# Expert phase with three up-projection banks, reassigned PSUM banks, and router, node-product and layer-norm work moved between stages

A Trainium2 kernel in raw Bass, reviewed for correctness before it was run.

## The reference

~~~python
import numpy as np
import jax
import jax.numpy as jnp
def _softmax(x, axis=-1):
    return jax.nn.softmax(x, axis=axis)
def _gelu(x):
    return jax.nn.gelu(x, approximate=True)
def _silu(x):
    return jax.nn.silu(x)
def _sigmoid(x):
    return jax.nn.sigmoid(x)
def _layernorm(x, axis=-1, eps=1e-05):
    m = jnp.mean(x, axis=axis, keepdims=True)
    v = jnp.var(x, axis=axis, keepdims=True)
    return (x - m) / jnp.sqrt(v + eps)
def _scatter_add(tgt, idx, src, axis=0):
    return tgt.at[idx].add(src)
def _segment_sum(src, seg, n):
    return jax.ops.segment_sum(src, seg, n)
kernel_name = 'mk_adj_ffn_d1_adj_r2_c25afa'
def setup_inputs(seed: int=0):
    np.random.seed(seed)
    _w = jnp.asarray
    def _rec_inputs():
        import jax
        import jax.numpy as jnp
        _gk = jax.random.key(seed)
        x = 7.22e-05 + 1 * jax.random.normal(jax.random.fold_in(_gk, 1), (16, 512, 128), jnp.float32)
        _a = jax.random.bernoulli(jax.random.fold_in(_gk, 2), 0.00390625, (512, 512))
        _a = jnp.logical_or(_a, jnp.swapaxes(_a, -1, -2))
        _a = jnp.logical_or(_a, jnp.eye(512, dtype=bool))
        _af = _a.astype(jnp.float32)
        _af = _af * jax.random.uniform(jax.random.fold_in(_gk, 3), (512, 512), jnp.float32, 0.05, 0.000976562)
        adj = _af
        return (x, adj)
    x, adj = _rec_inputs()
    def _L0_gnn_setup():
        import jax, jax.numpy as jnp
        import numpy as np
        N_STEPS = 8
        SPATIAL_SCALE = 1.0
        key = jax.random.key(seed)
        ks = jax.random.split(key, 6)
        B, N, D = (32, 512, 128)
        x = jax.random.normal(ks[0], (B, N, D), dtype=jnp.float32)
        adj_mx = jax.random.uniform(ks[1], (N, N), dtype=jnp.float32) / N
        alpha_train = jnp.ones((N,), dtype=jnp.float32)
        w = jnp.eye(D, dtype=jnp.float32) + 0.01 * jax.random.normal(ks[2], (D, D), dtype=jnp.float32)
        d = jax.random.uniform(ks[3], (D,), dtype=jnp.float32)
        fc_in_w = jax.random.normal(ks[4], (D, D), dtype=jnp.float32) * (1.0 / np.sqrt(D))
        fc_in_b = jnp.zeros((D,), dtype=jnp.float32)
        return {'x': x, 'adj_mx': adj_mx, 'alpha_train': alpha_train, 'w': w, 'd': d, 'fc_in_w': fc_in_w, 'fc_in_b': fc_in_b, 'vt': 0}
    _L0_gnn_all = _L0_gnn_setup()
    _L0_gnn_in = {k: v for k, v in _L0_gnn_all.items() if k in ('alpha_train', 'w', 'd', 'fc_in_w', 'fc_in_b')}
    del _L0_gnn_all
    def _L0_ffn_setup():
        import jax, jax.numpy as jnp
        import numpy as np
        NUM_EXPERTS = 8
        TOP_K = 2
        B, S, D = (8, 4096, 128)
        def _moe(tokens, router_w, w1, b1, w2, b2):
            N = tokens.shape[0]
            E = router_w.shape[0]
            logits = tokens.astype(jnp.float32) @ router_w.astype(jnp.float32).T
            probs = jax.nn.softmax(logits, axis=-1)
            rw, re = jax.lax.top_k(probs, TOP_K)
            if TOP_K > 1:
                rw = rw / jnp.maximum(rw.sum(-1, keepdims=True), 1e-12)
            rw = rw.astype(tokens.dtype)
            combine = jnp.zeros((N, E), tokens.dtype).at[jnp.arange(N)[:, None], re].set(rw)
            out = tokens
            for e in range(E):
                h = jax.nn.gelu(tokens @ w1[e] + b1[e], approximate=False)
                y = h @ w2[e] + b2[e]
                out = out + combine[:, e:e + 1] * y
            return out
        key = jax.random.key(seed)
        ks = jax.random.split(key, 4)
        scale = 1.0 / np.sqrt(D).astype(np.float32)
        return {'input_embeddings': jax.random.normal(ks[0], (B, S, D), jnp.float32), 'router_w': jax.random.normal(ks[1], (NUM_EXPERTS, D), jnp.float32) * scale, 'w1': jax.random.normal(ks[2], (NUM_EXPERTS, D, D), jnp.float32) * scale, 'b1': jnp.zeros((NUM_EXPERTS, D), jnp.float32), 'w2': jax.random.normal(ks[3], (NUM_EXPERTS, D, D), jnp.float32) * scale, 'b2': jnp.zeros((NUM_EXPERTS, D), jnp.float32)}
    _L0_ffn_all = _L0_ffn_setup()
    _L0_ffn_in = {k: v for k, v in _L0_ffn_all.items() if k in ('router_w', 'w1', 'b1', 'w2', 'b2')}
    del _L0_ffn_all
    return {'x': x, 'adj': adj, 'L0_gnn_alpha_train': _L0_gnn_in['alpha_train'], 'L0_gnn_w': _L0_gnn_in['w'], 'L0_gnn_d': _L0_gnn_in['d'], 'L0_gnn_fc_in_w': _L0_gnn_in['fc_in_w'], 'L0_gnn_fc_in_b': _L0_gnn_in['fc_in_b'], 'L0_ffn_router_w': _L0_ffn_in['router_w'], 'L0_ffn_w1': _L0_ffn_in['w1'], 'L0_ffn_b1': _L0_ffn_in['b1'], 'L0_ffn_w2': _L0_ffn_in['w2'], 'L0_ffn_b2': _L0_ffn_in['b2']}
def reference(x, adj, L0_gnn_alpha_train, L0_gnn_w, L0_gnn_d, L0_gnn_fc_in_w, L0_gnn_fc_in_b, L0_ffn_router_w, L0_ffn_w1, L0_ffn_b1, L0_ffn_w2, L0_ffn_b2):
    import jax
    import jax.numpy as jnp
    def _L0_gnn_ref(x, adj_mx, alpha_train, w, d, fc_in_w, fc_in_b, vt):
        import jax, jax.numpy as jnp
        import numpy as np
        N_STEPS = 8
        SPATIAL_SCALE = 1.0
        x0 = jax.lax.stop_gradient(x)
        h = jnp.einsum('bnd,ed->bne', x, fc_in_w) + fc_in_b
        alph = jax.nn.sigmoid(alpha_train)[:, None]
        d_clamped = jnp.clip(d, 0.0, 1.0)
        w_eff = w * d_clamped @ w.T
        dt = jnp.float32(SPATIAL_SCALE / N_STEPS)
        def euler_step(h, _):
            ax = jnp.einsum('nm,bmd->bnd', adj_mx, h)
            f = alph * 0.5 * (ax - h) + h @ w_eff - h + x0
            return (h + dt * f, None)
        h, _ = jax.lax.scan(euler_step, h, None, length=N_STEPS)
        return h
    def _L0_ffn_ref(input_embeddings, router_w, w1, b1, w2, b2):
        import jax, jax.numpy as jnp
        import numpy as np
        NUM_EXPERTS = 8
        TOP_K = 2
        B, S, D = (8, 4096, 128)
        def _moe(tokens, router_w, w1, b1, w2, b2):
            N = tokens.shape[0]
            E = router_w.shape[0]
            logits = tokens.astype(jnp.float32) @ router_w.astype(jnp.float32).T
            probs = jax.nn.softmax(logits, axis=-1)
            rw, re = jax.lax.top_k(probs, TOP_K)
            if TOP_K > 1:
                rw = rw / jnp.maximum(rw.sum(-1, keepdims=True), 1e-12)
            rw = rw.astype(tokens.dtype)
            combine = jnp.zeros((N, E), tokens.dtype).at[jnp.arange(N)[:, None], re].set(rw)
            out = tokens
            for e in range(E):
                h = jax.nn.gelu(tokens @ w1[e] + b1[e], approximate=False)
                y = h @ w2[e] + b2[e]
                out = out + combine[:, e:e + 1] * y
            return out
        b, s, d = input_embeddings.shape
        tokens = input_embeddings.reshape(b * s, d)
        return _moe(tokens, router_w, w1, b1, w2, b2).reshape(b, s, d)
    x = x + _L0_gnn_ref(_layernorm(x, axis=-1), adj, L0_gnn_alpha_train, L0_gnn_w, L0_gnn_d, L0_gnn_fc_in_w, L0_gnn_fc_in_b, 0)
    x = x + _L0_ffn_ref(_layernorm(x, axis=-1), L0_ffn_router_w, L0_ffn_w1, L0_ffn_b1, L0_ffn_w2, L0_ffn_b2)
    return x
_drawn_inputs = setup_inputs
def setup_inputs(seed=0):
    import zlib
    import numpy as np
    out = dict(_drawn_inputs(seed))
    spreads = {'L0_gnn_alpha_train': (1.0, 0.6),
     'L0_gnn_fc_in_b': (0.0, 0.1),
     'L0_ffn_b1': (0.0, 0.446),
     'L0_ffn_b2': (0.0, 0.307)}
    factors = {'adj': 3.03}
    for name, (base, spread) in spreads.items():
        noise = np.random.default_rng([zlib.crc32(name.encode()), seed]).standard_normal(out[name].shape)
        drawn = base * np.exp(spread * noise) if base else spread * noise
        out[name] = jnp.asarray(drawn.astype(out[name].dtype))
    for name, factor in factors.items():
        out[name] = (out[name] * factor).astype(out[name].dtype)
    return out
~~~

## The kernel before

This version passed the check below.

Parts that the change does not touch are left out, as marked.

~~~python
import concourse.bass as bass
from concourse import mybir
from contextlib import ExitStack
from math import comb as binomial
FP32 = mybir.dt.float32
F32R = mybir.dt.float32r
I32 = mybir.dt.int32
ALU = mybir.AluOpType
ACT = mybir.ActivationFunctionType
AX = mybir.AxisListType
P = 128
STEPS = 8
DT = 1.0 / STEPS
EPS = 1e-5
BABY = 3
LAG = 4
SPLIT_DVE = 4
RING = 5
def build(nc, x, adj, alpha, w, d, fc_w, fc_b, router_w, w1, b1, w2, b2, comb_rows, out):
    B, N, D = x.shape
    E = router_w.shape[0]
    NT = N // P
    GB = 2
    GROUPS = B // GB
    T = NT * GB
    ITEMS = GB * E
    W = GB * D
    C = 2 * E
    V = 5 * E
    K = STEPS + 1
    assert D == P and K == BABY * BABY and N == 512
    ctx = ExitStack()
    with ctx:
        def sb(name, shape, dt=FP32):
            return ctx.enter_context(nc.sbuf_tensor(name, shape, dt))
        def sem(name):
            return ctx.enter_context(nc.semaphore(name))
# ... lines 38 to 47 left out
        LT = sb("LT", [P, BABY, 2, NT, N], F32R)
        M = sb("M", [P, 2, BABY, BABY, D], F32R)
# ... lines 50 to 61 left out
        GT = sb("GT", [P, GB, BABY, 2, N], F32R)
        y1s = GT[:, 1].rearrange("p i s n -> p (i s n)")[:, 0:2 * T * D] \
            .rearrange("p (s t b c) -> p s t b c", s=2, t=NT, b=GB)
        Q = sb("Q", [P, BABY, NT, GB, D])
# ... lines 66 to 70 left out
        SK = scr[:, 0]
# ... lines 72 to 85 left out
        work = sb("work", [P, 5, N])
        hid = work[:, 0:2]
        scaled = work[:, 2:5]
        Lnat = work[:, 0:4]
# ... lines 90 to 101 left out
        bank = [ctx.enter_context(nc.psum_tensor(f"bank{i}", [P, 512], FP32)) for i in range(8)]
# ... lines 103 to 125 left out
        x0_hi, x0_lo = sem("x0_hi"), sem("x0_lo")
        x0t_mm, x0t_hi, x0t_lo = sem("x0t_mm"), sem("x0t_hi"), sem("x0t_lo")
        gt_mm, gt_hi, gt_lo = sem("gt_mm"), sem("gt_hi"), sem("gt_lo")
        q_mm, q_ready = sem("q_mm"), sem("q_ready")
        y2_hi, y2_lo = sem("y2_hi"), sem("y2_lo")
        y1_mm, y1_add = sem("y1_mm"), sem("y1_add")
        y1_hi, y1_lo = sem("y1_hi"), sem("y1_lo")
        xq_ready = sem("xq_ready")
        h8_mm, x1_add = sem("h8_mm"), sem("x1_add")
        z_ready, res_ready = sem("z_ready"), sem("res_ready")
        zt_mm, zt_hi, zt_lo = sem("zt_mm"), sem("zt_hi"), sem("zt_lo")
        zt_moved = sem("zt_moved")
        lg_mm, rt_own, rt_pre, rt_exp, comb_ready = (sem(n) for n in ("lg_mm", "rt_own", "rt_pre", "rt_exp", "comb_ready"))
        ct_mm, ct_copied, ct_high = sem("ct_mm"), sem("ct_copied"), sem("ct_high")
        comb_stored = sem("comb_stored")
        rep_in = [sem(f"rep_in{k}") for k in range(2 * GB)]
        up_mm, gelu_done, sc_ready = sem("up_mm"), sem("gelu_done"), sem("sc_ready")
        sc_hi, down_mm = sem("sc_hi"), sem("down_mm")
        sc_lo_pool, sc_lo_dve = sem("sc_lo_pool"), sem("sc_lo_dve")
        yt_copied, ot_mm = sem("yt_copied"), sem("ot_mm")
        out_add = sem("out_add")
        out_stored = sem("out_stored")
        LN_OWN = T + 2
        RT_OWN = 23
        GT_BANK = [2, 3, 0, 1]
        Y1_BANK = [2, 3, 0, 1]
        H8_BANK = [4, 5, 6, 7]
        Z_ITEM = 11
        UP_BANK, SUM_BANK = [4, 5], [0, 1]
        X0_BANK, X0_SETUP = [0, 4], [6, 7]
        CREP_BANK, FR_BANK = [1, 2, 3], [2, 0, 7]
        ZT_BANK, OT_BANK, LG_BANK, CT_BANK = [6, 7], [2, 3], 6, 7
        x_v = x.rearrange("(g b) (t p) c -> g b p t c", b=GB, p=P)
        out_v = out.rearrange("(g b) (t p) c -> g b p t c", b=GB, p=P)
        def of_group(v, g, b):
            return v[bass.ds(g, 1), b, :, :, :].rearrange("o p t c -> p (o t) c")
        def q_tile(i):
            return (i // 2) % GB, 2 * (i // 4) + i % 2
        def zt_part(s, b):
            return zT_next[:, s, :] if b == GB - 1 else zT[:, s, b, :]
        def low_of_dve(i):
            return i % SPLIT_DVE == SPLIT_DVE - 1
        def wait_low(engine, h, i):
            if low_of_dve(i):
                engine.wait_ge(sc_lo_dve, ITEMS // SPLIT_DVE * h + i // SPLIT_DVE + 1)
            else:
                engine.wait_ge(sc_lo_pool, (ITEMS - ITEMS // SPLIT_DVE) * h + i + 1 - i // SPLIT_DVE)
        block = ctx.enter_context(nc.Block())
        @block.sync
        def _(sp):
            sp.sem_inc(out_add, 1)
            sp.sem_inc(out_stored, 1)
            sp.dma_start(rows[A_COL:A_COL + NT, :], alpha.rearrange("(t p) -> t p", p=P)).then_inc(alpha_in, 16)
# ... lines 179 to 185 left out
            def store(h):
                for b in range(GB):
                    sp.wait_ge(out_add, 1 + GB * h + b + 1)
                    sp.dma_start(of_group(out_v, h, b), outs[:, b, :, :]).then_inc(out_stored, 16)
            load_x(0)
# ... lines 191 to 196 left out
            for b in range(GB):
                for k in range(4):
                    r = b * V + k * E
                    sp.dma_start(b2_raw[r:r + E, k // 2, b, :], b2).then_inc(b2_in, 16)
            def replicate(h, k, count, b, e):
                first = rep(b * E + e)
                dst = bass.AP(first.tensor, first.offset, [list(first.ap[0]), [N, count], [1, N]])
                src = comb_rows[bass.ds(h, 1), b, e:e + count, :].rearrange("o e n -> (o e) n").partition_broadcast(P)
                sp.dma_start(dst, src).then_inc(rep_in[k], 16)
            def expert_weights(h, g=None):
                sp.wait_ge(ct_copied, h + 1)
                for b in range(GB):
                    sp.dma_start(comb_rows[bass.ds(h, 1), b, :, :].rearrange("o e n -> (o e) n"),
                                 comb_out[b * V + 4 * E:(b + 1) * V, :]).then_inc(comb_stored, 16)
                if g is not None:
                    sp.wait_ge(q_ready, T * g + T)
                else:
                    sp.wait_ge(sc_ready, ITEMS * h)
                sp.wait_ge(comb_stored, 32 * h + 32)
                replicate(h, 0, 6, 0, 0)
                if g is not None:
                    sp.wait_ge(y1_add, NT * g + NT)
                replicate(h, 1, 2, 0, 6)
                if g is not None:
                    sp.wait_ge(h8_mm, NT * g + NT)
                replicate(h, 2, 6, 1, 0)
                replicate(h, 3, 2, 1, 6)
            next_x(1)
            next_x(2)
            with sp.Fori(1, GROUPS - 2) as g:
                expert_weights(g - 1, g)
                next_x(g + 2)
                store(g - 1)
            for g in range(GROUPS - 2, GROUPS):
                expert_weights(g - 1, g)
                store(g - 1)
# ... lines 233 to 236 left out
        def _(pool):
# ... lines 238 to 254 left out
            def item_low(h, i):
                pool.wait_ge(sc_hi, ITEMS * h + i + 1)
                nc.gpsimd.tensor_tensor(scs[:, i % RING, 1, :], scaled[:, i % 3, :],
                                        scs[:, i % RING, 0, :].bitcast(FP32), ALU.subtract).then_inc(sc_lo_pool, 1)
            def residual(h):
                pool.wait_ge(z_ready, h + 1)
                pool.wait_ge(out_add, 1 + GB * h)
                nc.gpsimd.tensor_tensor(res, x1, z, ALU.add).then_inc(res_ready, 1)
            inverse_root(0, 0)
            pool.wait_ge(lnat_hi, 1)
            nc.gpsimd.tensor_tensor(Lns[:, 1], Lnat, Lns[:, 0].bitcast(FP32), ALU.subtract).then_inc(lnat_lo, 1)
            for k in range(2):
                pool.wait_ge(wsp_hi, k + 1)
                nc.gpsimd.tensor_tensor((w1s, w2s)[k][:, 1], w12_raw[:, k],
                                        (w1s, w2s)[k][:, 0].bitcast(FP32), ALU.subtract).then_inc(wsp_lo, 1)
            def iteration(g, first=False, final=False):
                if not first:
                    residual(g - 1)
                if not final:
                    inverse_root(0, g + 1)
                pool.wait_ge(xg_copied, g + 1)
                pool.wait_ge(q_ready, T * g + T)
                nc.gpsimd.tensor_tensor(Q[:, 0], Q[:, 0], xg[:, :, :, :], ALU.add).then_inc(xq_ready, 1)
                if not final:
                    low_x0(g + 1)
                if first:
                    inverse_root(1, g)
                else:
                    for i in range(ITEMS):
                        if not low_of_dve(i):
                            item_low(g - 1, i)
# ... lines 286 to 296 left out
        def _(act):
# ... lines 298 to 310 left out
            def copy_x(g):
# ... lines 312 to 314 left out
                high(xg[:, :, :, :], xn[:, :, :, :]).then_inc(xg_copied, 1)
            def high_x0t(g, banks=X0_BANK):
                for b in range(GB):
                    act.wait_ge(x0t_mm, GB * g + b + 1)
                    high(GT[:, b, 0, 0, :], bank[banks[b]][:, :]).then_inc(x0t_hi, 1)
            def high_gt(g, k, turn):
                act.wait_ge(gt_mm, 2 * GB * g + turn + 1)
                high(GT[:, k // 2, 1 + k % 2, 0, :], bank[GT_BANK[k]][:, :]).then_inc(gt_hi, 1)
# ... lines 323 to 336 left out
            copy_x(0)
            high_gt(0, 0, 0)
            high_gt(0, 2, 1)
            high_x0t(0, X0_SETUP)
            high_lt(1)
            act.wait_ge(w12_in, 32)
            high(w1s[:, 0], w12_raw[:, 0]).then_inc(wsp_hi, 1)
            high(w2s[:, 0], w12_raw[:, 1]).then_inc(wsp_hi, 1)
            high_gt(0, 1, 2)
            high_gt(0, 3, 3)
            act.wait_ge(m_sum, BABY)
            high(M[:, 0], SK.rearrange("p (j i) c -> p j i c", i=BABY)).then_inc(m_hi, 1)
            high_lt(2)
            def copy_sum(h, b):
                act.wait_ge(down_mm, ITEMS * h + E * (b + 1))
                if b:
                    act.wait_ge(ot_mm, GB * h + b)
                high(yT[:, :], bank[SUM_BANK[b]][:, :]).then_inc(yt_copied, 1)
            def high_z(g, b):
                act.wait_ge(zt_mm, GB * g + b + 1)
                high(zt_part(0, b), bank[ZT_BANK[b]][:, :]).then_inc(zt_hi, 1)
            def route_exp(h):
                act.wait_ge(rt_pre, h + 1)
# ... lines 360 to 363 left out
            def copy_comb(h):
                act.wait_ge(ct_mm, h + 1)
                if not (isinstance(h, int) and h == 0):
                    act.wait_ge(comb_stored, 32 * h)
                high(comb_out[:, :], bank[CT_BANK][0:GB * V, :]).then_inc(ct_copied, 1)
                high(combT[:, :], bank[CT_BANK][0:GB * V, :]).then_inc(ct_high, 1)
            def item_high(h, i):
                act.wait_ge(sc_ready, ITEMS * h + i + 1)
                if i >= RING:
                    act.wait_ge(down_mm, ITEMS * h + i - RING + 1)
                high(scs[:, i % RING, 0, :], scaled[:, i % 3, :]).then_inc(sc_hi, 1)
            def experts(h, g=None, more=False):
                for i in range(ITEMS):
                    act.wait_ge(up_mm, ITEMS * h + i + 1)
                    if i >= 2:
                        act.wait_ge(sc_ready, ITEMS * h + i - 1)
                    e = i % E
                    nc.scalar.activation(hid[:, i % 2, :], bank[UP_BANK[i % 2]][:, :], ACT.Gelu,
                                         bias=cols[:, B1_COL + e:B1_COL + e + 1]).then_inc(gelu_done, 1)
                    if i >= 1:
                        item_high(h, i - 1)
                    if i == Z_ITEM and g is not None:
                        high_z(g, 0)
                    if i == E + LAG:
                        copy_sum(h, 0)
                    if i == E + LAG + 1 and g is not None:
                        high_z(g, 1)
                item_high(h, ITEMS - 1)
                if more:
                    high_x0t(g + 1)
                copy_sum(h, 1)
            def iteration(g, first=False, final=False):
                if not first:
                    move_zt(g - 1)
                    high_gt(g, 2, 2)
                    high_gt(g, 3, 3)
                for p in range(2):
                    act.wait_ge(q_ready, T * g + NT * (p + 1))
                    high(y2s[:, 0, 2 * p:2 * p + 2], Q[:, 2, 2 * p:2 * p + 2]).then_inc(y2_hi, 1)
                    if p == 0 and not first:
                        copy_comb(g - 1)
                if not final:
                    high_x0(g + 1)
                for t in range(NT):
                    act.wait_ge(y1_add, NT * g + t + 1)
                    high(y1s[:, 0, t], y1[:, t]).then_inc(y1_hi, 1)
                if not final:
                    copy_x(g + 1)
                if first:
                    high_x0t(g + 1)
                    for k in range(2):
                        high_gt(g + 1, k, k)
                    for b in range(GB):
                        high_z(g, b)
                    route_exp(g)
                else:
                    experts(g - 1, g, not final)
                    if not final:
                        high_gt(g + 1, 0, 0)
                    route_exp(g)
                    if not final:
                        high_gt(g + 1, 1, 1)
            iteration(0, first=True)
            with act.Fori(1, GROUPS - 1) as g:
                iteration(g)
            iteration(GROUPS - 1, final=True)
            move_zt(GROUPS - 1)
            copy_comb(GROUPS - 1)
            experts(GROUPS - 1)
        @block.vector
        def _(dve):
            v = nc.vector
            def low(dst, src, hi):
                return v.tensor_tensor(dst, src, hi.bitcast(FP32), ALU.subtract)
            def ln_stats(n, g, src, t):
                v.bn_stats(bn[:, n, t, :], src[:, t // GB, t % GB, :]).then_inc(ln_own[n], 1)
            def ln_var(n, g):
                mean_e, mean_o = bn[:, n, :, 1], bn[:, n, :, 4]
                dve.wait_ge(ln_own[n], LN_OWN * g + T)
# ... lines 443 to 446 left out
                v.tensor_tensor(mv[:, n, 1, :], mv[:, n, 1, :], mv[:, n, 1, :], ALU.mult)
                v.tensor_scalar(mv[:, n, 0, :], mv[:, n, 0, :], 0.5, None, ALU.mult)
                v.tensor_scalar(mv[:, n, 2, :], mv[:, n, 2, :], 1.0 / D, EPS, ALU.mult, ALU.add).then_inc(ln_own[n], 1)
                dve.wait_ge(ln_own[n], LN_OWN * g + T + 2)
# ... lines 451 to 455 left out
            def norm_x_stats(g, b):
                dve.wait_ge(x_in[b], 16 * g + 16)
                for t in range(NT):
                    ln_stats(0, g, xn, t * GB + b)
            def norm_x_scale(g, part, parts):
                if part == 0:
                    dve.wait_ge(ln_rstd[0], g + 1)
# ... lines 463 to 471 left out
            def low_lt(k, tiles=range(NT)):
                for a in tiles:
                    dve.wait_ge(lt_hi, NT * k + a + 1)
                    low(LT[:, k, 1, a, :], bank[4 + a][:, :], LT[:, k, 0, a, :]).then_inc(lt_lo, 1)
            def low_x0t(g, b, banks=X0_BANK):
                dve.wait_ge(x0t_hi, GB * g + b + 1)
                low(GT[:, b, 0, 1, :], bank[banks[b]][:, :], GT[:, b, 0, 0, :]).then_inc(x0t_lo, 1)
            def low_gt(g, k, turn):
                dve.wait_ge(gt_hi, 2 * GB * g + turn + 1)
                low(GT[:, k // 2, 1 + k % 2, 1, :], bank[GT_BANK[k]][:, :],
# ... lines 482 to 493 left out
            step(v.reciprocal(node[:, 2, :], node[:, 1, :]))
            v.tensor_scalar(node[:, 3, :], node[:, 2, :], DT * 0.5, None, ALU.mult).then_inc(node_ready, 1)
            step(v.tensor_scalar(node[:, 0, :], node[:, 2, :], -DT * 0.5, 1.0 - DT, ALU.mult, ALU.add))
            norm_x_stats(0, 1)
# ... lines 498 to 508 left out
            v.tensor_copy(wT[:, 0, :], bank[1][:, 0:P])
            v.tensor_scalar(wT[:, 1, :], bank[1][:, 0:P], dclip[:, :], None, ALU.mult).then_inc(wt_ready, 1)
            norm_x_scale(0, 0, 1)
            low_lt(0, [0])
# ... lines 513 to 517 left out
            dve.wait_ge(weff_mm, 1)
            v.tensor_scalar(Rp[:, 0, :], bank[1][:, P:2 * P], DT, None, ALU.mult).then_inc(pow_ready, 1)
            v.tensor_scalar(ident_dt[:, :], ident[:, :], DT, None, ALU.mult)
            power_out(1, 2, 1, bank[3])
# ... lines 522 to 589 left out
            def route(h):
# ... lines 591 to 594 left out
                def largest(prob, k):
# ... lines 596 to 600 left out
                    ]
                lg = bank[LG_BANK][:, 0:T * C].rearrange("p (t s e) -> p t e s", s=2, e=E)
                before_exp = [
                    lambda: v.tensor_reduce(rt[:, 2], lg, AX.X, ALU.add),
                    lambda: v.tensor_reduce(rm[:, 0, :], rt[:, 2], AX.X, ALU.max),
                ]
                after_exp = [
# ... lines 608 to 617 left out
                    lambda: v.tensor_tensor(rm[:, 5, :], rm[:, 3, :], rm[:, 4, :], ALU.add),
                    lambda: v.tensor_scalar(rm[:, 6, :], rm[:, 5, :], 1e-12, None, ALU.max),
                    lambda: v.reciprocal(rm[:, 7, :], rm[:, 6, :]),
                    lambda: v.tensor_tensor(rt[:, 5], rt[:, 3], rt[:, 0], ALU.mult),
# ... lines 622 to 643 left out
                return start, go_on
            def low_z(g, b):
                dve.wait_ge(zt_hi, GB * g + b + 1)
                low(zt_part(1, b), bank[ZT_BANK[b]][:, :], zt_part(0, b)).then_inc(zt_lo, 1)
            def add_out(h, b):
                dve.wait_ge(ot_mm, GB * h + b + 1)
                dve.wait_ge(res_ready, h + 1)
                dve.wait_ge(out_stored, 1 + 32 * h)
                v.tensor_tensor(outs[:, b, :, :], bank[OT_BANK[b]][:, :].rearrange("p (t c) -> p t c", c=D),
                                res[:, :, b, :], ALU.add).then_inc(out_add, 1)
            def scale_item(h, i):
                dve.wait_ge(gelu_done, ITEMS * h + i + 1)
                if i % E in (0, 6):
                    dve.wait_ge(rep_in[2 * (i // E) + (i % E) // 6], 16 * h + 16)
                if i >= 3:
                    wait_low(dve, h, i - 3)
                v.tensor_tensor(scaled[:, i % 3, :], hid[:, i % 2, :], rep(i),
                                ALU.mult).then_inc(sc_ready, 1)
            def item_low(h, i):
                dve.wait_ge(sc_hi, ITEMS * h + i + 1)
                low(scs[:, i % RING, 1, :], scaled[:, i % 3, :], scs[:, i % RING, 0, :]).then_inc(sc_lo_dve, 1)
            def norm_x1(g, part):
                if part < 2:
                    if part == 0:
                        dve.wait_ge(x1_add, NT * g + NT)
                    for t in range(4 * part, 4 * part + 4):
                        ln_stats(1, g, x1, t)
                elif part == 2:
                    ln_var(1, g)
                elif 5 <= part < 9:
                    if part == 5:
# ... lines 675 to 677 left out
                    if part == 8:
                        last.then_inc(z_ready, 1)
            def experts(h, g=None, more=False):
                for i in range(ITEMS):
                    scale_item(h, i)
                    if i >= 1 and low_of_dve(i - 1):
                        item_low(h, i - 1)
                    if g is not None:
                        norm_x1(g, i)
                    if i == Z_ITEM and g is not None:
                        low_z(g, 0)
                    if i == E + 5:
                        add_out(h, 0)
                    if i == E + 6 and g is not None:
                        low_z(g, 1)
                if low_of_dve(ITEMS - 1):
                    item_low(h, ITEMS - 1)
                if more:
                    for b in range(GB):
                        low_x0t(g + 1, b)
                    low_gt(g + 1, 0, 0)
                add_out(h, 1)
                if g is not None:
                    route_start, route_on = route(g)
                    route_start()
                    route_on(0)
                if more:
                    low_gt(g + 1, 1, 1)
            def iteration(g, first=False, final=False):
                _, route_on = route(g - 1)
                if not first:
                    route_on(1)
                if not final:
                    for b in range(GB):
                        norm_x_stats(g + 1, b)
                    ln_var(0, g + 1)
                if not first:
                    low_gt(g, 2, 2)
                    route_on(2)
                    route_on(3)
                    low_gt(g, 3, 3)
                def low_y2(p):
                    dve.wait_ge(y2_hi, 2 * g + p + 1)
                    low(y2s[:, 1, 2 * p:2 * p + 2], Q[:, 2, 2 * p:2 * p + 2],
                        y2s[:, 0, 2 * p:2 * p + 2]).then_inc(y2_lo, 1)
                if first:
                    dve.wait_ge(wsp_lo, 2)
                else:
                    dve.wait_ge(res_ready, g)
                for i in range(T):
                    b, t = q_tile(i)
                    dve.wait_ge(q_mm, T * g + i + 1)
                    src = bank[GT_BANK[i % 4]][:, 0:BABY * D].rearrange("p (j c) -> p j c", c=D)
                    v.tensor_tensor(Q[:, :, t, b, :], src, bias[:, t], ALU.add).then_inc(q_ready, 1)
                    if not final and 2 <= i < 6:
                        norm_x_scale(g + 1, i - 2, 4)
                    if i == T - 3:
                        low_y2(0)
                low_y2(1)
                def low_y1(t):
                    dve.wait_ge(y1_hi, NT * g + t + 1)
                    low(y1s[:, 1, t], y1[:, t], y1s[:, 0, t]).then_inc(y1_lo, 1)
                for t in range(NT):
                    dve.wait_ge(y1_mm, NT * g + t + 1)
                    if t == 0:
# ... lines 743 to 749 left out
                for t in range(NT):
                    dve.wait_ge(h8_mm, NT * g + t + 1)
                    v.tensor_tensor(x1[:, t], bank[H8_BANK[t]][:, 0:W].rearrange("p (b c) -> p b c", c=D),
                                    Q[:, 0, t], ALU.add).then_inc(x1_add, 1)
                    if first:
                        dve.wait_ge(x1_add, NT * g + t + 1)
                        for tb in (2 * t, 2 * t + 1):
                            ln_stats(1, g, x1, tb)
                if first:
                    norm_x1(g, 2)
                    for b in range(GB):
                        low_x0t(g + 1, b)
                    for part in range(5, 9):
                        norm_x1(g, part)
                    for k in range(2):
                        low_gt(g + 1, k, k)
                    for b in range(GB):
                        low_z(g, b)
                    route_start, route_on = route(g)
                    route_start()
                    route_on(0)
                else:
                    experts(g - 1, g, not final)
            iteration(0, first=True)
            with dve.Fori(1, GROUPS - 1) as g:
                iteration(g)
            iteration(GROUPS - 1, final=True)
            _, route_on = route(GROUPS - 1)
            for part in range(1, 4):
                route_on(part)
            experts(GROUPS - 1)
        @block.tensor
        def _(pe):
            def mm3(dst, wh, wl, xh, xl, start, stop):
                pe.matmul(dst, wh, xh, start=start, stop=False)
                pe.matmul(dst, wh, xl, start=False, stop=False)
                return pe.matmul(dst, wl, xh, start=False, stop=stop)
            def nodes_product_tile(k, t):
                b, pw = k // 2, k % 2
                last = mm3(bank[GT_BANK[k]][:, :], x0s[:, 0, t, b, :], x0s[:, 1, t, b, :],
                           LT[:, pw, 0, t, :], LT[:, pw, 1, t, :], t == 0, t == NT - 1)
                if t == NT - 1:
                    last.then_inc(gt_mm, 1)
            def nodes_product(k):
                for t in range(NT):
                    nodes_product_tile(k, t)
            def transpose_x0(b, banks=X0_BANK):
                for t in range(NT):
                    last = pe.transpose(bank[banks[b]][:, t * P:(t + 1) * P], x0[:, t, b, :], ident[:, :])
# ... lines 799 to 806 left out
            def power_tile(k, a):
                for t in range(NT):
                    c = slice(a * P, (a + 1) * P)
                    last = mm3(bank[4 + a][:, :], Lns[:, 0, t, c], Lns[:, 1, t, c],
                               LT[:, k - 1, 0, t, :], LT[:, k - 1, 1, t, :], t == 0, t == NT - 1)
                last.then_inc(lt_mm, 1)
# ... lines 813 to 815 left out
            R = NT + E + 2 + E
# ... lines 817 to 833 left out
            pe.wait_ge(x0_lo, GB)
            nodes_product(2)
            pe.wait_ge(pow_ready, 2)
            pe.matmul(bank[3][:, 0:2 * P], Rp[:, 1, :], Rp[:, 0:2, :], start=True, stop=True).then_inc(pow_mm, 1)
# ... lines 838 to 846 left out
            for c in range(BABY):
                times_powers(bank[CREP_BANK[c]], cols[:, FB_COL:FB_COL + 1].to_broadcast([P, P]), c).then_inc(crep_mm, 1)
            pe.wait_ge(x0t_lo, GB)
            power_tile(1, 2)
            power_tile(1, 3)
# ... lines 852 to 859 left out
            for t in range(NT):
                for m in range(NT):
                    for s in range(2):
                        last = pe.matmul(bank[0][:, BABY * D + 2 * t:BABY * D + 2 * t + 2],
                                         LT[:, 0, s, m, t * P:(t + 1) * P], ones_v[:, m, :],
                                         start=(m == 0 and s == 0), stop=(m == NT - 1 and s == 1))
            last.then_inc(v2_mm, 1)
            pe.wait_ge(lt_lo, 2 * NT)
            pe.wait_ge(crep_ready, BABY)
            nodes_product(1)
            nodes_product(3)
            feature_powers(2)
            for a in range(NT):
# ... lines 873 to 875 left out
            def horner(src, banks, done, ready, parts):
                for tiles, count in parts:
                    pe.wait_ge(ready, count)
                    for t in range(NT):
                        yield tiles, t
                        for m in tiles:
                            c = slice(t * P, (t + 1) * P)
                            last = mm3(bank[banks[t]][:, 0:W], LT[:, 2, 0, m, c], LT[:, 2, 1, m, c],
                                       src[:, 0, m], src[:, 1, m], m == 0, m == NT - 1)
                        if tiles[-1] == NT - 1:
                            last.then_inc(done, 1)
            def logits(h):
                pe.wait_ge(zt_lo, GB * h + GB)
                for t in range(T):
                    for s in range(2):
                        c = slice((t // GB) * P, (t // GB + 1) * P)
                        last = pe.matmul(bank[LG_BANK][:, t * C:(t + 1) * C], zt_part(s, t % GB)[:, c], rts[:, :],
                                         start=(s == 0), stop=(s == 1))
                last.then_inc(lg_mm, 1)
            def transpose_comb(h):
                pe.wait_ge(comb_ready, h + 1)
                for t in range(NT):
                    last = pe.transpose(bank[CT_BANK][0:GB * V, t * P:(t + 1) * P],
                                        cc[:, t * GB:(t + 1) * GB, :, :].rearrange("p b k e -> p (b k e)"), ident[:, :])
                last.then_inc(ct_mm, 1)
            def transpose_z(g, b):
                pe.wait_ge(z_ready, g + 1)
                for t in range(NT):
                    last = pe.transpose(bank[ZT_BANK[b]][:, t * P:(t + 1) * P], z[:, t, b, :], ident[:, :])
                last.then_inc(zt_mm, 1)
            def transpose_out(h, b):
                pe.wait_ge(yt_copied, GB * h + b + 1)
                for t in range(NT):
                    last = pe.transpose(bank[OT_BANK[b]][:, t * P:(t + 1) * P], yT[:, t * P:(t + 1) * P], ident[:, :])
                last.then_inc(ot_mm, 1)
            def experts(h, g=None, more=False):
                for s in range(ITEMS + LAG):
                    if s < ITEMS:
                        b, e = s // E, s % E
                        if s >= 2:
                            pe.wait_ge(gelu_done, ITEMS * h + s - 1)
                        elif g is not None:
                            pe.wait_ge(x1_add, NT * g + s + 1)
                        if s == E:
                            pe.wait_ge(zt_moved, h + 1)
                        mm3(bank[UP_BANK[s % 2]][:, :], w1s[:, 0, e, :], w1s[:, 1, e, :],
                            zT[:, 0, b, :], zT[:, 1, b, :], True, True).then_inc(up_mm, 1)
                        if e == LAG - 1:
                            pe.matmul(bank[SUM_BANK[b]][:, :], b2s[:, b, :], combT[:, :], start=True, stop=False)
                    if s == Z_ITEM and g is not None:
                        transpose_z(g, 0)
                    if s == Z_ITEM + 1 and g is not None:
                        transpose_z(g, 1)
                    if s == ITEMS - 1 and g is not None:
                        logits(g)
                    if s == ITEMS and more:
                        pe.wait_ge(x0_ready, g + 2)
                        transpose_x0(0)
                    if s == ITEMS + 1 and more:
                        pe.wait_ge(gelu_done, ITEMS * h + ITEMS - 1)
                        transpose_x0(1)
                    i = s - LAG
                    if i >= 0:
                        b, e = i // E, i % E
                        wait_low(pe, h, i)
                        mm3(bank[SUM_BANK[b]][:, :], w2s[:, 0, e, :], w2s[:, 1, e, :],
                            scs[:, i % RING, 0, :], scs[:, i % RING, 1, :], False, e == E - 1).then_inc(down_mm, 1)
                    if s == E + LAG + 1:
                        transpose_out(h, 0)
                if more:
                    pe.wait_ge(x0_lo, GB * (g + 1) + GB)
                    pe.wait_ge(out_add, 1 + GB * h + 1)
                    nodes_product(0)
                transpose_out(h, 1)
                if more:
                    pe.wait_ge(out_add, 1 + GB * h + GB)
                    nodes_product(1)
            def iteration(g, first=False, final=False):
                if not first:
                    pe.wait_ge(x0t_lo, GB * g + GB)
                    nodes_product(2)
                    nodes_product(3)
                else:
                    pe.wait_ge(m_lo, 1)
                for i in range(T):
                    b, t = q_tile(i)
                    if i in (0, 2):
                        pe.wait_ge(gt_lo, 2 * GB * g + (2 * GB if first else 2 * b + 2))
                    if i >= 4:
                        pe.wait_ge(q_ready, T * g + i - 3)
                    dst = bank[GT_BANK[i % 4]][:, 0:BABY * D]
                    c = slice(t * P, (t + 1) * P)
                    for k in range(BABY):
                        last = mm3(dst, GT[:, b, k, 0, c], GT[:, b, k, 1, c], M[:, 0, :, k, :], M[:, 1, :, k, :],
                                   k == 0, k == BABY - 1)
                    last.then_inc(q_mm, 1)
                    if i == NT - 1 and not first:
                        transpose_comb(g - 1)
                if first:
# ... lines 975 to 978 left out
                        pe.wait_ge(q_ready, T * g + NT + t + 1)
                if not first:
                    pe.wait_ge(ct_high, g)
                for _ in horner(y1s, H8_BANK, h8_mm, y1_lo,
                                [((0,), NT * g + 1), ((1,), NT * g + 2), ((2, 3), NT * g + 4)]):
                    pass
                if first:
                    pe.wait_ge(x0_ready, g + 2)
                    transpose_x0(0)
                    pe.wait_ge(x1_add, NT * g + 1)
                    transpose_x0(1)
                    pe.wait_ge(x0_lo, GB * (g + 2))
                    nodes_product(0)
                    nodes_product(1)
                    for b in range(GB):
                        transpose_z(g, b)
                    logits(g)
                else:
                    experts(g - 1, g, not final)
            iteration(0, first=True)
            with pe.Fori(1, GROUPS - 1) as g:
                iteration(g)
            iteration(GROUPS - 1, final=True)
            transpose_comb(GROUPS - 1)
            pe.wait_ge(ct_high, GROUPS)
            experts(GROUPS - 1)
_INS = ['x', 'adj', 'L0_gnn_alpha_train', 'L0_gnn_w', 'L0_gnn_d', 'L0_gnn_fc_in_w', 'L0_gnn_fc_in_b',
        'L0_ffn_router_w', 'L0_ffn_w1', 'L0_ffn_b1', 'L0_ffn_w2', 'L0_ffn_b2']
def kernel(**inputs):
# ... lines 1008 to 1013 left out
    for name in _INS:
        a = _np.ascontiguousarray(inputs[name])
        arrays[f"in_{name}_dram"] = a
        args.append(nc.dram_tensor(f"in_{name}_dram", a.shape, _mybir.dt.from_np(a.dtype), kind="ExternalInput").ap())
    shape = arrays["in_x_dram"].shape
    E, (B, N) = inputs["L0_ffn_router_w"].shape[0], shape[0:2]
    args.append(nc.dram_tensor("comb_rows", (B // 2, 2, E, N), _mybir.dt.float32, kind="Internal").ap())
    args.append(nc.dram_tensor("out_0_dram", shape, _mybir.dt.float32, kind="ExternalOutput").ap())
# ... lines 1022 to 1025 left out
~~~

## The change

The change lets the tensor engine run one expert further ahead by rotating the up projections over three PSUM banks. The z transposes, output transposes, logits and x0 transposes move to other banks to make room. The third node product, part of the routing and the next group's layer-norm steps move to places where their engines would otherwise wait. The first replicated expert weights arrive as two DMAs, so scaling of items 0 and 1 can start sooner.

~~~diff
--- before.py
+++ after.py
@@ -137,9 +137,9 @@
         zt_moved = sem("zt_moved")
         lg_mm, rt_own, rt_pre, rt_exp, comb_ready = (sem(n) for n in ("lg_mm", "rt_own", "rt_pre", "rt_exp", "comb_ready"))
         ct_mm, ct_copied, ct_high = sem("ct_mm"), sem("ct_copied"), sem("ct_high")
         comb_stored = sem("comb_stored")
-        rep_in = [sem(f"rep_in{k}") for k in range(2 * GB)]
+        rep_in = [sem(f"rep_in{k}") for k in range(5)]
         up_mm, gelu_done, sc_ready = sem("up_mm"), sem("gelu_done"), sem("sc_ready")
         sc_hi, down_mm = sem("sc_hi"), sem("down_mm")
         sc_lo_pool, sc_lo_dve = sem("sc_lo_pool"), sem("sc_lo_dve")
         yt_copied, ot_mm = sem("yt_copied"), sem("ot_mm")
@@ -149,13 +149,14 @@
         RT_OWN = 23
         GT_BANK = [2, 3, 0, 1]
         Y1_BANK = [2, 3, 0, 1]
         H8_BANK = [4, 5, 6, 7]
-        Z_ITEM = 11
-        UP_BANK, SUM_BANK = [4, 5], [0, 1]
-        X0_BANK, X0_SETUP = [0, 4], [6, 7]
+        REP_ITEMS = [0, 2, 6, 8, 14]
+        Z_ITEM = 10
+        UP_BANK, SUM_BANK = [4, 5, 6], [0, 1]
+        X0_BANK, X0_SETUP = [0, 5], [6, 7]
         CREP_BANK, FR_BANK = [1, 2, 3], [2, 0, 7]
-        ZT_BANK, OT_BANK, LG_BANK, CT_BANK = [6, 7], [2, 3], 6, 7
+        ZT_BANK, OT_BANK, LG_BANK, CT_BANK = [7, 3], [2, 6], 7, 7
         x_v = x.rearrange("(g b) (t p) c -> g b p t c", b=GB, p=P)
         out_v = out.rearrange("(g b) (t p) c -> g b p t c", b=GB, p=P)
         def of_group(v, g, b):
             return v[bass.ds(g, 1), b, :, :, :].rearrange("o p t c -> p (o t) c")
@@ -212,16 +213,17 @@
                     sp.wait_ge(q_ready, T * g + T)
                 else:
                     sp.wait_ge(sc_ready, ITEMS * h)
                 sp.wait_ge(comb_stored, 32 * h + 32)
-                replicate(h, 0, 6, 0, 0)
+                replicate(h, 0, 2, 0, 0)
+                replicate(h, 1, 4, 0, 2)
                 if g is not None:
                     sp.wait_ge(y1_add, NT * g + NT)
-                replicate(h, 1, 2, 0, 6)
+                replicate(h, 2, 2, 0, 6)
                 if g is not None:
                     sp.wait_ge(h8_mm, NT * g + NT)
-                replicate(h, 2, 6, 1, 0)
-                replicate(h, 3, 2, 1, 6)
+                replicate(h, 3, 6, 1, 0)
+                replicate(h, 4, 2, 1, 6)
             next_x(1)
             next_x(2)
             with sp.Fori(1, GROUPS - 2) as g:
                 expert_weights(g - 1, g)
@@ -377,26 +379,25 @@
                     act.wait_ge(up_mm, ITEMS * h + i + 1)
                     if i >= 2:
                         act.wait_ge(sc_ready, ITEMS * h + i - 1)
                     e = i % E
-                    nc.scalar.activation(hid[:, i % 2, :], bank[UP_BANK[i % 2]][:, :], ACT.Gelu,
+                    nc.scalar.activation(hid[:, i % 2, :], bank[UP_BANK[i % 3]][:, :], ACT.Gelu,
                                          bias=cols[:, B1_COL + e:B1_COL + e + 1]).then_inc(gelu_done, 1)
                     if i >= 1:
                         item_high(h, i - 1)
-                    if i == Z_ITEM and g is not None:
+                    if i == Z_ITEM + 1 and g is not None:
                         high_z(g, 0)
-                    if i == E + LAG:
+                    if i == Z_ITEM + 2:
+                        if g is not None:
+                            high_z(g, 1)
                         copy_sum(h, 0)
-                    if i == E + LAG + 1 and g is not None:
-                        high_z(g, 1)
                 item_high(h, ITEMS - 1)
                 if more:
                     high_x0t(g + 1)
                 copy_sum(h, 1)
             def iteration(g, first=False, final=False):
                 if not first:
                     move_zt(g - 1)
-                    high_gt(g, 2, 2)
                     high_gt(g, 3, 3)
                 for p in range(2):
                     act.wait_ge(q_ready, T * g + NT * (p + 1))
                     high(y2s[:, 0, 2 * p:2 * p + 2], Q[:, 2, 2 * p:2 * p + 2]).then_inc(y2_hi, 1)
@@ -410,9 +411,9 @@
                 if not final:
                     copy_x(g + 1)
                 if first:
                     high_x0t(g + 1)
-                    for k in range(2):
+                    for k in range(3):
                         high_gt(g + 1, k, k)
                     for b in range(GB):
                         high_z(g, b)
                     route_exp(g)
@@ -422,8 +423,9 @@
                         high_gt(g + 1, 0, 0)
                     route_exp(g)
                     if not final:
                         high_gt(g + 1, 1, 1)
+                        high_gt(g + 1, 2, 2)
             iteration(0, first=True)
             with act.Fori(1, GROUPS - 1) as g:
                 iteration(g)
             iteration(GROUPS - 1, final=True)
@@ -652,10 +654,10 @@
                 v.tensor_tensor(outs[:, b, :, :], bank[OT_BANK[b]][:, :].rearrange("p (t c) -> p t c", c=D),
                                 res[:, :, b, :], ALU.add).then_inc(out_add, 1)
             def scale_item(h, i):
                 dve.wait_ge(gelu_done, ITEMS * h + i + 1)
-                if i % E in (0, 6):
-                    dve.wait_ge(rep_in[2 * (i // E) + (i % E) // 6], 16 * h + 16)
+                if i in REP_ITEMS:
+                    dve.wait_ge(rep_in[REP_ITEMS.index(i)], 16 * h + 16)
                 if i >= 3:
                     wait_low(dve, h, i - 3)
                 v.tensor_tensor(scaled[:, i % 3, :], hid[:, i % 2, :], rep(i),
                                 ALU.mult).then_inc(sc_ready, 1)
@@ -683,14 +685,12 @@
                     if i >= 1 and low_of_dve(i - 1):
                         item_low(h, i - 1)
                     if g is not None:
                         norm_x1(g, i)
-                    if i == Z_ITEM and g is not None:
-                        low_z(g, 0)
-                    if i == E + 5:
+                    if i in (Z_ITEM + 1, Z_ITEM + 2) and g is not None:
+                        low_z(g, i - Z_ITEM - 1)
+                    if i == E + LAG + 2:
                         add_out(h, 0)
-                    if i == E + 6 and g is not None:
-                        low_z(g, 1)
                 if low_of_dve(ITEMS - 1):
                     item_low(h, ITEMS - 1)
                 if more:
                     for b in range(GB):
@@ -702,20 +702,16 @@
                     route_start()
                     route_on(0)
                 if more:
                     low_gt(g + 1, 1, 1)
+                    route_on(1)
+                    low_gt(g + 1, 2, 2)
             def iteration(g, first=False, final=False):
                 _, route_on = route(g - 1)
-                if not first:
-                    route_on(1)
                 if not final:
                     for b in range(GB):
                         norm_x_stats(g + 1, b)
-                    ln_var(0, g + 1)
                 if not first:
-                    low_gt(g, 2, 2)
-                    route_on(2)
-                    route_on(3)
                     low_gt(g, 3, 3)
                 def low_y2(p):
                     dve.wait_ge(y2_hi, 2 * g + p + 1)
                     low(y2s[:, 1, 2 * p:2 * p + 2], Q[:, 2, 2 * p:2 * p + 2],
@@ -728,10 +724,14 @@
                     b, t = q_tile(i)
                     dve.wait_ge(q_mm, T * g + i + 1)
                     src = bank[GT_BANK[i % 4]][:, 0:BABY * D].rearrange("p (j c) -> p j c", c=D)
                     v.tensor_tensor(Q[:, :, t, b, :], src, bias[:, t], ALU.add).then_inc(q_ready, 1)
-                    if not final and 2 <= i < 6:
-                        norm_x_scale(g + 1, i - 2, 4)
+                    if not first and i < 2:
+                        route_on(2 + i)
+                    if not final and i == 2:
+                        ln_var(0, g + 1)
+                    if not final and i >= 4:
+                        norm_x_scale(g + 1, i - 4, 4)
                     if i == T - 3:
                         low_y2(0)
                 low_y2(1)
                 def low_y1(t):
@@ -760,15 +760,16 @@
                     for b in range(GB):
                         low_x0t(g + 1, b)
                     for part in range(5, 9):
                         norm_x1(g, part)
-                    for k in range(2):
+                    for k in range(3):
                         low_gt(g + 1, k, k)
                     for b in range(GB):
                         low_z(g, b)
                     route_start, route_on = route(g)
                     route_start()
                     route_on(0)
+                    route_on(1)
                 else:
                     experts(g - 1, g, not final)
             iteration(0, first=True)
             with dve.Fori(1, GROUPS - 1) as g:
@@ -911,29 +912,29 @@
             def experts(h, g=None, more=False):
                 for s in range(ITEMS + LAG):
                     if s < ITEMS:
                         b, e = s // E, s % E
-                        if s >= 2:
-                            pe.wait_ge(gelu_done, ITEMS * h + s - 1)
+                        if s >= 3:
+                            pe.wait_ge(gelu_done, ITEMS * h + s - 2)
                         elif g is not None:
                             pe.wait_ge(x1_add, NT * g + s + 1)
                         if s == E:
                             pe.wait_ge(zt_moved, h + 1)
-                        mm3(bank[UP_BANK[s % 2]][:, :], w1s[:, 0, e, :], w1s[:, 1, e, :],
+                        mm3(bank[UP_BANK[s % 3]][:, :], w1s[:, 0, e, :], w1s[:, 1, e, :],
                             zT[:, 0, b, :], zT[:, 1, b, :], True, True).then_inc(up_mm, 1)
                         if e == LAG - 1:
                             pe.matmul(bank[SUM_BANK[b]][:, :], b2s[:, b, :], combT[:, :], start=True, stop=False)
                     if s == Z_ITEM and g is not None:
                         transpose_z(g, 0)
                     if s == Z_ITEM + 1 and g is not None:
                         transpose_z(g, 1)
-                    if s == ITEMS - 1 and g is not None:
+                    if s == ITEMS - 2 and g is not None:
                         logits(g)
                     if s == ITEMS and more:
                         pe.wait_ge(x0_ready, g + 2)
                         transpose_x0(0)
                     if s == ITEMS + 1 and more:
-                        pe.wait_ge(gelu_done, ITEMS * h + ITEMS - 1)
+                        pe.wait_ge(gelu_done, ITEMS * h + ITEMS - 2)
                         transpose_x0(1)
                     i = s - LAG
                     if i >= 0:
                         b, e = i // E, i % E
@@ -947,14 +948,13 @@
                     pe.wait_ge(out_add, 1 + GB * h + 1)
                     nodes_product(0)
                 transpose_out(h, 1)
                 if more:
-                    pe.wait_ge(out_add, 1 + GB * h + GB)
                     nodes_product(1)
+                    pe.wait_ge(x0t_lo, GB * g + 2 * GB)
+                    nodes_product(2)
             def iteration(g, first=False, final=False):
                 if not first:
-                    pe.wait_ge(x0t_lo, GB * g + GB)
-                    nodes_product(2)
                     nodes_product(3)
                 else:
                     pe.wait_ge(m_lo, 1)
                 for i in range(T):
@@ -984,13 +984,15 @@
                     pass
                 if first:
                     pe.wait_ge(x0_ready, g + 2)
                     transpose_x0(0)
-                    pe.wait_ge(x1_add, NT * g + 1)
+                    pe.wait_ge(x1_add, NT * g + 2)
                     transpose_x0(1)
                     pe.wait_ge(x0_lo, GB * (g + 2))
                     nodes_product(0)
                     nodes_product(1)
+                    pe.wait_ge(x0t_lo, GB * (g + 2))
+                    nodes_product(2)
                     for b in range(GB):
                         transpose_z(g, b)
                     logits(g)
                 else:
~~~

## The check

The check is the build for the chip, then a run in the instruction-level simulator with its race detector on. The run must end, and the outputs must be finite and agree with the reference within bounds. The ways it can end:

A. it passes
B. a data race: two accesses to the same memory (SBUF, PSUM or DRAM) that nothing orders, a PSUM bank conflict among them
C. a semaphore race: a wait that different increments can meet, or an increment or clear that is not ordered with a wait and can change what the wait sees
D. deadlock or hang: instructions wait on each other for ever, whether the build finds the cycle, the simulator stops, or the run times out
E. NaN or inf turns up in an output or on the way
F. wrong values: finite, but they differ from the reference by more than the check allows
G. a read of memory that was never written or still holds another tile's data, or an access out of bounds
H. the build refuses the kernel: no space, an operand or instruction that the hardware rules do not allow, or a check of the builder such as low-precision accumulation
I. the chip stops the program with an error

## The review, before the run

The main risk is the new bank map, because a bank's old ordering argument does not carry over to its new users. Banks 6, 5, 7, 0 and 3 are followed below, in the steady trips (`g` = 1..6), the peeled first trip or the tail.

**Bank 6** (H8 tile 2, `UP_BANK[2]`, `OT_BANK[1]`).
- Item 2 takes `pe.wait_ge(x1_add, NT * g + s + 1)`, which is NT*g+3, so H8 tile 2 has been read.
- Items from 3 on wait for `gelu_done` of item s-3, the right distance for three banks.
- `transpose_out(h, 1)` follows `wait_low` of item 15, so item 14's Gelu is done.
- The dropped `out_add` wait is covered. The next writer in a steady trip is horner, behind `y1_lo`, which DVE raises after `add_out(h, 1)`. In the tail, `comb_ready` does the same before `experts(GROUPS - 1)`.

**Bank 5** (`X0_BANK[1]`).
- The last up item in it is 13, and `gelu_done >= ITEMS*h+14` covers that.
- In the first trip, `x1_add >= NT*g+2` covers H8 tile 1.

**Bank 7** (H8 tile 3, z half 0, logits, comb).
- `z_ready` covers the H8 read, and `zt_lo` covers the z reads before the logits.
- `comb_ready` covers the logits read before `transpose_comb`, and `ct_high` covers comb before horner.

**Bank 0**. `nodes_product(2)` now waits for `x0t_lo` of group g+1, so both readers of the transposed x0 are done.

**Bank 3** (`GT_BANK[1]`, now also `ZT_BANK[1]`).
- In steady trips the z transpose comes at s = 11. The logits at s = 14 wait for `zt_lo`, and `nodes_product(1)` comes after that. This is safe.
- The peeled trip has the opposite order: PE issues `nodes_product(0)`, `nodes_product(1)`, `nodes_product(2)`, then `transpose_z(g, b)` for both halves.
- `nodes_product(1)` leaves group 1's product in bank 3. ACT reads it in `high_gt(1, 1, 1)` after `gt_mm >= 6`. DVE reads it in `low_gt(1, 1, 1)` after `gt_hi >= 6`.
- `transpose_z(0, 1)` then overwrites bank 3, and its only wait is `pe.wait_ge(z_ready, g + 1)`.
- DVE raises `z_ready` in `norm_x1(g, 8)`, which stands before `for k in range(3): low_gt(g+1, k, k)`. That wait therefore says nothing about the DVE read.
- ACT's read is not ordered either. The `x0t_lo` wait before `nodes_product(2)` depends on `high_x0t`, which ACT issues before `high_gt`.
- PE never waits on `gt_lo` between the product and the transpose. The time of `nodes_product(2)` may hide the overlap, but no semaphore edge exists.
- The old `ZT_BANK = [6, 7]` did not overlap the node-product banks, so this hazard is new. The PSUM page of the Trainium skill says engines sharing a bank and quadrant need semaphore ordering, since the hardware does not arbitrate.
- The repair would be `pe.wait_ge(gt_lo, 6)` before `transpose_z(0, 1)`, or doing the z transposes before `nodes_product(1)`.

**Counts.** GT turns stay 0,1,2,3 on PE, ACT and DVE. Turn 3 runs in the next trip, and the q-tile waits of 4g+2 and 4g+4 still hold. `REP_ITEMS` 0, 2, 6, 8, 14 match the five `replicate` calls, each giving one increment of 16 per h.

**Routing.** Each group still gets parts 0 to 3 once: part 1 in the previous trip, parts 2 and 3 after q tiles 0 and 1. The last group's parts 1 to 3 run in the tail.

**Deadlock.** `transpose_z` at s = 10 needs DVE item 8, fed by PE step 8. `copy_sum(h, 0)` at item 12 needs down item 7, issued at step 11. `transpose_comb` needs only q tiles 0 and 1 from DVE. Pool reaches `inverse_root(0, g + 1)` without first needing all of `q_ready`, so the later `ln_var` closes no cycle.

**Shapes and numerics.** The arithmetic is unchanged, and the 2+4 replicate split stays inside the former six-item run.

The place that deserves the least trust is `transpose_z(g, b)` in the `if first:` branch on PE, for b = 1.

Chances: A 8%, B 82%, C 2%, D 3%, E 0.5%, F 3%, G 0.5%, H 0.5%, I 0.5%.
Forecast: B.

## The result

The version failed with a data race.

~~~text
PsumBankConflict: PSUM bank conflict (core 0): PE WRITE(bank3) and the earlier Activation READ(bank3) both use PSUM bank 3, partitions 0-31, and nothing orders them: the earlier instruction is Activation instruction #48 and engine PE is only synchronized with Activation instructions through #46. Two engines may not access one 2048-byte PSUM bank within the same 32-partition quadrant at the same time, reads included and whether or not their bytes overlap (here partitions 0-127 on Activation and 0-127 on PE): the bank is one single-ported RAM per partition and the hardware does not arbitrate. On trn2 the NEFF runs to completion and NRT reports TRAINIUM_NC_ERROR_TYPE_PSUM_COLLISION (NRT_EXEC_COMPLETED_WITH_ERR, code 1004), a colliding read can return corrupted data and a colliding Activation or DVE write is mostly dropped; measured for every pairing of a PE write, an Activation read or write and a DVE read or write in one block, clean across quadrants and across banks. Order the two with a semaphore wait, or put them on different banks. (neuron-cc's scheduler fences such pairs, in a pass concourse does not run; Tile serializes the accesses to each PSUM bank.)
Prior Instruction I-485 : ACT Activation wait:S[gt_mm]>=6 out=[dt.float32r@GT_set+2048:[[6144, 128], [1, 512]]] in=[dt.float32@bank3_set:[[512, 128], [1, 512]], 0, 1, 0] func=ActivationFunctionType.Copy  update:S[gt_hi]++1
Current Instruction I-2501 :  PE Matmult wait:S[z_ready]>=1 out=[dt.float32@bank3_set:[[512, 128], [1, 128]]] in=[dt.float32@ident_set:[[128, 128], [1, 128]], dt.float32@scr_set+128:[[2304, 128], [1, 128]]] start_tensor_calc=True stop_tensor_calc=True is_transpose=True tile_size=(128, 128) tile_position=(0, 0) 
~~~

## The repair

A later version passed the same check. Against the failing version:

~~~diff
--- before.py
+++ after.py
@@ -986,18 +986,19 @@
                     pe.wait_ge(x0_ready, g + 2)
                     transpose_x0(0)
                     pe.wait_ge(x1_add, NT * g + 2)
                     transpose_x0(1)
                     pe.wait_ge(x0_lo, GB * (g + 2))
                     nodes_product(0)
                     nodes_product(1)
                     pe.wait_ge(x0t_lo, GB * (g + 2))
                     nodes_product(2)
+                    pe.wait_ge(gt_lo, 2 * GB * (g + 1) + 2)
                     for b in range(GB):
                         transpose_z(g, b)
                     logits(g)
                 else:
                     experts(g - 1, g, not final)
             iteration(0, first=True)
             with pe.Fori(1, GROUPS - 1) as g:
                 iteration(g)
             iteration(GROUPS - 1, final=True)
~~~

## Why

The change set `ZT_BANK` to `[7, 3]`, while `GT_BANK` stayed `[2, 3, 0, 1]`. Among its other uses, bank 3 now holds both the result of `nodes_product(1)` and the second half of transposed z. In the old map, z used banks 6 and 7, which no node product used.

In the peeled first trip (`g` = 0), PE runs these steps in order.

1. `nodes_product(0)` and `nodes_product(1)` raise `gt_mm` from 4, the four setup products, to 5 and 6. The second one leaves its result in bank 3.
2. `pe.wait_ge(x0t_lo, GB * (g + 2))` waits for 4, and `nodes_product(2)` writes bank 0.
3. `transpose_z(g, b)` for b = 0 writes bank 7, and for b = 1 writes bank 3, each behind `pe.wait_ge(z_ready, g + 1)`.

ACT reads the product in `high_gt(1, 1, 1)`. Its wait is 2·2·1 + 1 + 1 = 6, which is the `wait:S[gt_mm]>=6` of the message. The output offset 2048 in `GT` is block 2, high half, for b = 0. The PE instruction writes bank 3 from its first column and reads `scr_set+128`. That fits the first tile of the b = 1 transpose.

Neither PE wait reaches that read.

- `x0t_lo` at 4 means DVE has finished both `low_x0t` calls, so ACT has finished both copies of `high_x0t(g + 1)`. ACT issues `high_gt` only after those.
- DVE raises `z_ready` in `norm_x1(g, 8)`. That stands after `low_x0t` but before the `low_gt` loop, so it proves no more about ACT.

The message fits this: PE knows ACT through #46, and the read is #48. If each copy counts as one instruction, #46 is the second `high_x0t` copy, #47 is `high_gt(1, 0, 0)` and #48 is `high_gt(1, 1, 1)`. DVE's own read of bank 3 in `low_gt(1, 1, 1)` has no edge to the transpose either. The message names only the ACT read.

In the later trips the order is reversed. `transpose_z(g, 1)` comes at s = 11. `logits(g)` at s = 14 waits for `zt_lo`, and `nodes_product(1)` follows the loop. In those trips bank 3 is released before the product is written.

The repair is one line, `pe.wait_ge(gt_lo, 2 * GB * (g + 1) + 2)`, which is 6 for `g` = 0. The setup accounts for 4, the value PE waits for before the first q tiles, and `low_gt(1, 0, 0)` and `low_gt(1, 1, 1)` make 5 and 6. The increment itself lies in lines left out. `low_gt(1, 1, 1)` waits for `gt_hi` at 6, so `gt_lo` at 6 proves that both the ACT read and the DVE read are finished.

This is a real ordering edge, so it cures the fault. It closes no cycle, because the products it depends on are issued before it on PE. It also puts the b = 0 transpose in bank 7 behind the wait, which this hazard did not require. Everything else in the change is untouched, and that version passed.

The runs do not show whether the two accesses overlapped in simulated time. On that point the message says that nothing orders them.

## On a chip

It could do harm there: the PSUM page of the Trainium skill says that two engines on one bank and quadrant at the same time raise `PSUM_COLLISION` (status 1004), and that colliding reads return wrong data. By the code, a transpose that landed before the reads would also put z values in place of the node product. Nothing shown measures whether the matmuls of `nodes_product(2)` give enough time to avoid this in practice.

## The review in hindsight

The review was right, in both the letter and the place. The deciding step was to follow bank 3 separately in the peeled trip and notice that "The peeled trip has the opposite order". It then asked what each PE wait proves: `z_ready` is raised before the `low_gt` loop, and `x0t_lo` rests on copies that ACT issues before `high_gt`. Those two arguments are the gap between #46 and #48 in the message.

The proposed wait, `pe.wait_ge(gt_lo, 6)`, has the same value as the repair. The repair places it before both transposes, while the review placed it before the second. The review's other proposal, doing the z transposes before `nodes_product(1)`, would not be enough alone: `nodes_product(1)` would then overwrite bank 3 with no wait for `high_z` and `low_z`, which ACT and DVE issue after their `high_gt` and `low_gt` loops. The banks it closed as safe did not stop the repaired version.

## What to carry to other kernels

When a buffer moves to another PSUM bank, list every other user of that bank and find the semaphore edge between each pair on different engines, separately for peeled trips and for the loop body, since the two may issue the same steps in opposite orders. A wait proves nothing about what its producer engine issues after the increment, so look at where the increment stands relative to the read that matters. If the bank is read by two engines in a chain, check that the wait covers the last reader's read, for example by that read's own increment, and that this reader itself waited for the first.
